# A change to a kernel

A Trainium2 kernel in raw Bass. Each change is traced through the code before it is run; then its result is given, and at the end why.

## The inputs

From the reference program:

~~~python
kernel_name = 'mk_gps_d2_gnn_r8_40cd40'
~~~

The reference program's inputs, by name, type and shape:

~~~text
x: float32 [1250, 512]
src: int32 [40000]
dst: int32 [40000]
edge_attr_8: float32 [40000, 8]
L0_gnn_Wq: float32 [512, 512]
L0_gnn_bq: float32 [512]
L0_gnn_Wk: float32 [512, 512]
L0_gnn_bk: float32 [512]
L0_gnn_Wv: float32 [512, 512]
L0_gnn_bv: float32 [512]
L0_gnn_Wo: float32 [512, 512]
L0_gnn_bo: float32 [512]
L0_gnn_ln_att_g: float32 [512]
L0_gnn_ln_att_b: float32 [512]
L0_gnn_ln_ff_g: float32 [512]
L0_gnn_ln_ff_b: float32 [512]
L0_gnn_W1: float32 [1024, 512]
L0_gnn_b1: float32 [1024]
L0_gnn_W2: float32 [512, 1024]
L0_gnn_b2: float32 [512]
L0_mix_Wq: float32 [512, 8, 64]
L0_mix_bq: float32 [8, 64]
L0_mix_Wk: float32 [512, 8, 64]
L0_mix_bk: float32 [8, 64]
L0_mix_Wv: float32 [512, 8, 64]
L0_mix_bv: float32 [8, 64]
L0_mix_Wo: float32 [8, 64, 512]
L0_mix_bo: float32 [512]
L0_mix_ln1_scale: float32 [512]
L0_mix_ln1_bias: float32 [512]
L0_mix_W1: float32 [512, 256]
L0_mix_b1: float32 [256]
L0_mix_W2: float32 [256, 512]
L0_mix_b2: float32 [512]
L0_mix_ln2_scale: float32 [512]
L0_mix_ln2_bias: float32 [512]
L0_ffn_ln_g: float32 [512]
L0_ffn_ln_b: float32 [512]
L0_ffn_Wq: float32 [512, 512]
L0_ffn_Wk: float32 [512, 512]
L0_ffn_Wv: float32 [512, 512]
L0_ffn_Wo: float32 [512, 512]
L0_ffn_qn_g: float32 [64]
L0_ffn_kn_g: float32 [64]
L0_ffn_gate_W: float32 [512, 8]
L0_ffn_gate_b: float32 [8]
L0_ffn_W1: float32 [8, 512, 256]
L0_ffn_b1: float32 [8, 256]
L0_ffn_W2: float32 [8, 256, 512]
L0_ffn_b2: float32 [8, 512]
L1_gnn_W_gcn: float32 [512, 512]
L1_gnn_b_gcn: float32 [512]
L1_gnn_W_dense: float32 [512, 512]
L1_gnn_b_dense: float32 [512]
L1_mix_w_qkv: float32 [1536, 512]
L1_mix_w_proj: float32 [512, 512]
L1_mix_b_proj: float32 [512]
L1_mix_w_q: float32 [8, 64]
L1_mix_w_k: float32 [8, 64]
L1_ffn_w_q: float32 [512, 512]
L1_ffn_keys: float32 [8, 256, 2, 32]
L1_ffn_weight_down_embed: float32 [8192, 512]
L1_ffn_weight_up_embed: float32 [8192, 512]
~~~

## The kernel

This version passes the check below. Parts that the changes do not touch are left out, as marked.

~~~python
from contextlib import ExitStack
import concourse.bass as bass
from concourse import mybir
ALU = mybir.AluOpType
ACT = mybir.ActivationFunctionType
AX_X = mybir.AxisListType.X
F32 = mybir.dt.float32
I32 = mybir.dt.int32
U32 = mybir.dt.uint32
BF16 = mybir.dt.bfloat16
F16 = mybir.dt.float16
KEY_HIGH = 2048.0
NODES = 1250
TP = 125
TILES = NODES // TP
C = 512
KC = C // 128
HEADS = 8
DH = C // HEADS
PAIRS = HEADS // 2
EDGES = 40000
EP = 128
EC = 320
USED = -(-EDGES // EP)
# ... lines 25 to 30 left out
ROW = HEADS + 1
CELLS = NODES * NODES
TABLE_ROWS = 1564032
# ... lines 34 to 46 left out
SLOT = 5120
def gps_two_layers(nc, d):
    ctx = ExitStack()
    with ctx:
        def sem(name):
            return ctx.enter_context(nc.semaphore(name))
        TOP = 53200
        arena = ctx.enter_context(nc.sbuf_tensor("arena", [128, TOP], F32))
# ... lines 55 to 58 left out
            def take(self, n):
                self.at += n
                assert self.at <= self.end, (self.at, self.end)
                return arena[:, self.at - n:self.at]
        def bank(b, n=1):
            return banks[:, b * BANK:(b + n) * BANK]
# ... lines 65 to 70 left out
        def tok(t, n=1):
            return slice(t * TP, (t + n) * TP)
        X = rows(arena[:, 0:SLOT])
        XN = rows(arena[:, SLOT:2 * SLOT])
        slot = [arena[:, (2 + i) * SLOT:(3 + i) * SLOT] for i in range(4)]
        BIG = 6 * SLOT
        SMALL = 42480
        const = Space(SMALL, TOP)
        ident = const.take(128)
# ... lines 80 to 101 left out
        def link(dve, ins):
            steps["dve"] += 1
            ins.then_inc(s_dve, 1)
            dve.wait_ge(s_dve, steps["dve"])
# ... lines 106 to 109 left out
        def leave_stage(eng, name):
            steps[name] += 1
            eng.drain().then_inc(s_stage, 1)
            eng.wait_ge(s_stage, 3 * steps[name])
        def pass_stage(eng, name):
            steps[name] += 1
            eng.drain().then_inc(s_stage, 1)
# ... lines 117 to 146 left out
        def transpose_tile(dst, src):
            for k in range(KC):
                last = nc.tensor.transpose(dst[:, k, :], src[:, k * 128:(k + 1) * 128], ident[0:TP, 0:TP])
# ... lines 150 to 154 left out
        def unused_products(dst, moving, n):
            for _ in range(n):
                nc.tensor.matmul(dst, ident[0:moving.shape[0], :], moving, start=True, stop=True)
        def load(eng, dst, name, s):
# ... lines 159 to 161 left out
            eng.dma_start(dst, src).then_inc(s, 16)
        EVEN = 112
        def spread(eng, dst, src, s):
            eng.dma_start(dst[0:EVEN], src[0:EVEN]).then_inc(s, 16)
            eng.dma_start(dst[EVEN:TP], src[EVEN:TP]).then_inc(s, 16)
        ZERO_LINE, ZERO_LINES = 576, 8
        zeros = arena[:, BIG:BIG + ZERO_LINE]
        s_table0 = sem("first_of_table_zeroed")
        s_table1 = sem("rest_of_table_zeroed")
        TC = 2 * UP
        TURNS = EC // TC
        KEYS_AT = TOP - 4 * UP * EP
        LINES = 2 * TURNS
# ... lines 175 to 179 left out
        edge = Space(36864, SMALL)
        vals = edge.take(EC * ROW)
        key = edge.take(EC)
        cell = edge.take(EC)
        away = edge.take(EC)
        later = edge.take(2 * EP)
        spill = edge.take(2 * GE)
        repeats = edge.take(TC)
        in_prev, in_next, key2 = (edge.take(UP) for _ in range(3))
        in_even = [edge.take(EP // 2).bitcast(BF16) for _ in range(UP)]
# ... lines 190 to 201 stand in the diff
        parts3 = marks.take((EC + 1) * ROW * 3 // 2 + 1).bitcast(BF16)
        by_part = parts3[:, 3 * ROW:3 * ROW + EC * ROW * 3].rearrange("p (n w) -> p n w", w=3)
        top_keys = Space(KEYS_AT, TOP)
        keyrow = [[top_keys.take(UP * EP) for _ in range(2)] for _ in range(2)]
# ... lines 206 to 212 left out
        s_part = sem("weight_parts_ready")
        s_wide = sem("key_lines_spread")
        s_row = sem("key_rows_copied")
        s_same = sem("equal_keys_marked")
# ... lines 217 to 222 stand in the diff
        s_bias_in = sem("bias_rows_spread")
        s_bias_out = sem("bias_rows_copied")
        def bias_bank(i):
            return bank(BIAS_BANKS[i % 4] if i < MIX_BIASES else 2 + i - MIX_BIASES)
        def spread_bias(pe, i):
            if 4 <= i < MIX_BIASES:
                pe.wait_ge(s_bias_out, i - 3)
            for half in range(2):
                r = 2 * i + half
                last = nc.tensor.matmul(bias_bank(i)[0:TP, half * C // 2:(half + 1) * C // 2],
                                        ident[0:2 * BIASES, r:r + 1].to_broadcast([2 * BIASES, TP]), bias_rows,
                                        start=True, stop=True)
            last.then_inc(s_bias_in, 1)
        def copy_bias(act, i, row):
            act.wait_ge(s_bias_in, i + 1)
            nc.scalar.activation(row[0:TP, :], bias_bank(i)[0:TP, :], ACT.Copy).then_inc(s_bias_out, 1)
        def const_pool(pool):
            nc.gpsimd.memset(zeros, 0.0).then_inc(s_const, 1)
            nc.gpsimd.memset(ident, 0.0)
# ... lines 242 to 247 stand in the diff
            pool.wait_ge(s_const, 2)
            nc.gpsimd.affine_select(out=ident, in_=ident, compare_op=ALU.not_equal, fill=1.0, base=0,
                                    pattern=[[-1, 128]], channel_multiplier=1)
            own = later[0:EP, 0:EP]
            nc.gpsimd.affine_select(out=own, in_=own, compare_op=ALU.is_gt, fill=0.0, base=0,
                                    pattern=[[-1, EP]], channel_multiplier=1).then_inc(s_const, 1)
        def const_sp(sp):
            sp.dma_start(src_i[0:EP, :].bitcast(I32), d["src"]).then_inc(s_sd_in, 16)
            sp.dma_start(dst_i[0:EP, :].bitcast(I32), d["dst"]).then_inc(s_sd_in, 16)
            sp.dma_start(bias_rows, d["L0_bias_rows"]).then_inc(s_sd_in, 16)
            sp.dma_start(bias[0:EP, 0:EC * HEADS], d["edge_attr_8"]).then_inc(s_bias, 16)
            spread(sp, X[0:TP, :, :].rearrange("p t c -> p (t c)"), d["x"], s_x)
        ZERO = EP * ZERO_LINES * ZERO_LINE
        ZERO_PARTS = TABLE_ROWS * ROW // ZERO
        ZERO_REST = (TABLE_ROWS * ROW - ZERO_PARTS * ZERO) // EP
        REST_LINES = 9
        assert EP * ZERO_REST + ZERO_PARTS * ZERO == TABLE_ROWS * ROW and ZERO_REST % REST_LINES == 0
        ZERO_FIRST = 2
        FIRST_ROWS = ZERO_FIRST * ZERO // ROW
        ZEROED_FIRST = 16 * (ZERO_FIRST + 1)
        ZEROED_REST = 16 * (ZERO_PARTS - ZERO_FIRST) + 1
        def zero_part(sp, n, s):
            flat = d["table"].rearrange("r w -> (r w)")
            sp.dma_start(flat[n * ZERO:(n + 1) * ZERO].rearrange("(p r a) -> p r a", p=EP, r=ZERO_LINES),
                         zeros.unsqueeze(1).to_broadcast([EP, ZERO_LINES, ZERO_LINE])).then_inc(s, 16)
        def zero_table(sp):
            sp.wait_ge(s_const, 1)
            flat = d["table"].rearrange("r w -> (r w)")
            for n in range(ZERO_FIRST):
                zero_part(sp, n, s_table0)
            sp.dma_start(flat[ZERO_PARTS * ZERO:TABLE_ROWS * ROW].rearrange("(p r a) -> p r a", p=EP, r=REST_LINES),
# ... lines 279 to 284 left out
        def table_zeroed(eng):
            eng.wait_ge(s_table0, ZEROED_FIRST)
            eng.wait_ge(s_table1, ZEROED_REST)
        def key_rows_act(act):
            act.wait_ge(s_keyT, 2)
            nc.scalar.activation(keysT[:, 0:4 * EP], bank(2), ACT.Copy)
            nc.scalar.activation(keysT[:, 4 * EP:KEY_BLOCKS * EP], bank(4)[:, 0:EP], ACT.Copy).then_inc(s_keyT, 1)
            act.wait_ge(s_wide, 1)
            nc.scalar.activation(keyrow[1][1][0:EP, (UP - 1) * EP:UP * EP], bank(5)[0:EP, 0:EP],
                                 ACT.Copy).then_inc(s_row, 1)
# ... lines 295 to 297 left out
        def spread_key(dst, c):
            b, k = divmod(c % EC, BLOCK_KEYS)
# ... lines 300 to 310 left out
        def copy_row(act, h):
# ... lines 312 to 317 left out
            nc.scalar.activation(keyrow[n % 2][half][0:EP, :], line_bank(h)[0:EP, :], ACT.Copy).then_inc(s_row, 1)
        def edges_dve(dve):
            dve.wait_ge(s_sd_in, 48)
            dve.wait_ge(s_const, 3)
            nc.vector.tensor_copy(key[0:EP, :], dst_i[0:EP, :].bitcast(I32))
            nc.vector.tensor_copy(spill[0:EP, GE:2 * GE], spill[0:EP, 0:GE].bitcast(I32))
            link(dve, nc.vector.tensor_copy(src_f[0:EP, :], src_i[0:EP, :].bitcast(I32)))
            link(dve, nc.vector.scalar_tensor_tensor(out=key[0:EP, :], in0=key[0:EP, :], scalar=float(NODES),
# ... lines 326 to 331 stand in the diff
            by_block = key[0:EP, :].rearrange("p (b c) -> p b c", c=BLOCK_KEYS)
            link(dve, nc.vector.tensor_scalar(key_halves[0:EP, :, 0, :], by_block, 1.0 / KEY_HIGH, None, ALU.mult))
            nc.vector.scalar_tensor_tensor(out=key_halves[0:EP, :, 1, :], in0=key_halves[0:EP, :, 0, :], scalar=-KEY_HIGH,
                                           in1=by_block, op0=ALU.mult, op1=ALU.add).then_inc(s_keyT, 1)
            nc.vector.tensor_tensor(away[0:EP, :].rearrange("p (g c) -> p g c", c=GE),
                                    spill[0:EP, GE:2 * GE].unsqueeze(1).to_broadcast([EP, GROUPS, GE]),
                                    key[0:EP, :].rearrange("p (g c) -> p g c", c=GE), ALU.subtract)
            by_edge = vals[0:EP, :].rearrange("p (c w) -> p c w", w=ROW)
            nc.vector.memset(by_edge[:, :, HEADS:ROW], 1.0)
            nc.vector.tensor_reduce(hmax[0:EP, 0:1], key[0:EP, 0:EARLY * TC], AX_X, ALU.max)
            dve.wait_ge(s_bias, 16)
            by_head = bias[0:EP, 0:EC * HEADS].rearrange("p (c h) -> p h c", h=HEADS)
            nc.vector.tensor_reduce(hmax[0:EP, 1:9], by_head, AX_X, ALU.max).then_inc(s_hstep, 1)
            dve.wait_ge(s_hstep, 2)
            link(dve, nc.vector.tensor_reduce(hmax[0:9, 9:10], bank(0)[0:9, 0:EP], AX_X, ALU.max))
            nc.vector.tensor_scalar(hmax[0:9, 16:24], ident[0:9, 1:9], hmax[0:9, 9:10], None,
                                    ALU.mult).then_inc(s_hstep, 1)
            link(dve, nc.vector.tensor_scalar(hmax[0:1, 32:33], hmax[0:1, 9:10], float(FIRST_ROWS), float(ZEROED_REST),
                                              ALU.is_ge, ALU.mult))
            nc.vector.tensor_scalar(hmax[0:1, 33:34].bitcast(U32), hmax[0:1, 32:33], 1.0, None, ALU.max)
            dve.wait_ge(s_hstep, 4)
            link(dve, nc.vector.tensor_copy(hmax[0:EP, 24:32], bank(1)[0:EP, 0:8]))
            flat = bias[0:EP, 0:EC * HEADS].rearrange("p (c h) -> p c h", h=HEADS)
            nc.vector.tensor_tensor(flat, flat, hmax[0:EP, 24:32].unsqueeze(1).to_broadcast([EP, EC, HEADS]),
                                    ALU.subtract).then_inc(s_hstep, 1)
        def rest_left(dve, w):
            dve.wait_ge(s_part, 4 + 2 * w)
            left = (vals, rest)[w - 1]
            nc.vector.tensor_tensor(rest[0:EP, FIRST_VALS:], left[0:EP, FIRST_VALS:EC * ROW],
                                    by_part[0:EP, FIRST_VALS:, w - 1], ALU.subtract).then_inc(s_part, 1)
        def mark(dve, n):
# ... lines 363 to 369 left out
            for k in range(UP):
# ... lines 371 to 373 left out
                nc.vector.scalar_tensor_tensor(
                    out=in_even[k][0:EP, :], in0=row(2 * k, 1), scalar=key[0:EP, c:c + 1], in1=later[0:EP, 0:EP],
                    op0=ALU.is_equal, op1=ALU.mult, accum_out=repeats[0:EP, 2 * k:2 * k + 1])
                last = nc.vector.scalar_tensor_tensor(
                    out=odd_prev[k][0:EP, :], in0=row(2 * k, 1), scalar=key[0:EP, c + 1:c + 2],
# ... lines 379 to 382 left out
            odd_keys = key[0:EP, cols_n].rearrange("p (k c) -> p k c", c=2)[:, :, 1]
# ... lines 384 to 394 left out
            nc.vector.scalar_tensor_tensor(out=repeats[0:EP, :], in0=repeats[0:EP, :], scalar=0.0,
                                           in1=away[0:EP, cols_n], op0=ALU.is_gt, op1=ALU.mult).then_inc(s_first, 1)
# ... lines 397 to 399 left out
        def settle(dve, n):
            dve.wait_ge(s_sum, n + 1)
            nc.vector.tensor_reduce(total[0:EP, :], sums_bank(n)[0:EP, 0:TC * ROW * 3]
                                    .rearrange("p (n w) -> p n w", w=3), AX_X, ALU.add).then_inc(s_first, 1)
# ... lines 404 to 425 left out
        def weight_part(act, w, first):
# ... lines 427 to 429 left out
            nc.scalar.activation(by_part[0:EP, span, w], (vals, rest)[w > 0][0:EP, span], ACT.Copy).then_inc(s_part, 1)
        def edges_act(act):
# ... lines 432 to 435 left out
            by_edge = vals[0:EP, :].rearrange("p (c w) -> p c w", w=ROW)
# ... lines 437 to 447 left out
        def parts_pool(pool):
            pool.wait_ge(s_hstep, 5)
            need = nc.gpsimd.value_load(hmax[0:1, 33:34].bitcast(U32), min_val=1, max_val=ZEROED_REST)
# ... lines 451 to 456 left out
        def edges_pe(pe):
# ... lines 458 to 468 left out
            nc.tensor.transpose(bank(0)[0:9, 0:EP], hmax[0:EP, 0:9], ident[0:EP, 0:EP]).then_inc(s_hstep, 1)
# ... lines 470 to 479 left out
        def edges_pool(pool):
# ... lines 481 to 483 left out
            for c in range(USED):
                if c == EARLY * TC:
                    pool.wait_ge(s_table1, ZEROED_REST)
                if c % TC == 0:
                    pool.wait_ge(s_group, c // TC + 1)
                if c >= 2:
                    pool.wait_ge(s_scat[c % 2], 16 * (c // 2))
# ... lines 491 to 496 stand in the diff
        wm = Space(4 * SLOT, 6 * SLOT)
        wq_m, wk_m, wv_m = (chunks(wm.take(KC * C), C) for _ in range(3))
        wo_m = chunks(wm.take(KC * C), C)
# ... lines 500 to 640 left out
        def mix_act(act):
            for t in range(TILES + 1):
                if t < TILES:
# ... lines 644 to 646 left out
                    nc.scalar.activation(xT_m[t % 2], chunks(bank(0)[:, :], TP), ACT.Copy).then_inc(m_xT, 1)
# ... lines 648 to 653 left out
                if t >= 1:
                    act.wait_ge(m_tq, t)
                    nc.scalar.activation(qT_m[:, :, tok(t - 1)], chunks(bank(5)[:, :], TP), ACT.Copy).then_inc(m_qT, 1)
# ... lines 657 to 659 left out
            for t in range(TILES):
# ... lines 661 to 663 left out
                nc.scalar.activation(xT_m[t % 2], chunks(bank(4)[:, :], TP), ACT.Copy).then_inc(m_aT, 1)
# ... lines 665 to 667 left out
            def hT(t):
# ... lines 669 to 671 left out
                nc.scalar.activation(xT_m[t % 2], chunks(bank(t % 2)[:, :], TP), ACT.Copy).then_inc(m_hT, 1)
# ... lines 673 to 815 left out
        CH = [(0, 512), (512, 1024), (1024, NODES)]
# ... lines 817 to 826 left out
        fold = Space(BIG, 33792)
        wgd_out, bias_out = chunks(fold.take(KC * C), C), fold.take(C)
# ... lines 829 to 837 left out
        s_fold = sem("folded_weights_stored")
        f_step = sem("fold_step")
# ... lines 840 to 847 left out
        def gnn_sp(sp):
# ... lines 849 to 851 left out
            sp.wait_ge(s_sum, TURNS)
        def gnn_dve(dve):
# ... lines 854 to 866 left out
            for t in range(TILES):
# ... lines 868 to 874 left out
                if t + 2 < TILES:
                    z(t + 2)
                n = GNN_TURN + t
                if t >= 1:
# ... lines 879 to 884 stand in the diff
            nc.vector.memset(eye32, 0.0)
            link(dve, nc.vector.memset(shiftT, 0.0))
            for s in (0, 64):
                nc.vector.tensor_copy(pick[s:s + 8, :, :],
                                      ident[s:s + 8, s:s + 8].unsqueeze(2).to_broadcast([8, HEADS, TP]))
            nc.vector.memset(eye32[:, 0:64:33], 1.0)
            for h in range(HEADS):
                r = 32 * (h % 4) + h // 4
                last = nc.vector.tensor_copy(pick8[:, DH * h:DH * (h + 1)], ident[:, r:r + 1].to_broadcast([128, DH]))
            last.then_inc(g_pick, 1)
            by_part_max = part_max[0:TP, :].rearrange("p (t j e c) -> p t j e c", t=TILES, j=PAIRS, e=2)
            for u, (t, j, a, b) in enumerate(MAX_UNITS):
                dve.wait_ge(g_s, u + 1)
                both = banks[0:TP, 2 * (u % 4) * BANK:(2 * (u % 4) + 2) * BANK].rearrange("p (e n) -> p e n", e=2)
                nc.vector.tensor_reduce(by_part_max[:, t, j, :, u % 3], both[:, :, 0:b - a], AX_X,
                                        ALU.max).then_inc(g_mx, 1)
            dve.wait_ge(g_mx, len(MAX_UNITS))
            link(dve, nc.vector.tensor_reduce(shift_g[0:TP, :], part_max[0:TP, :].rearrange("p (h c) -> p h c", c=3),
                                              AX_X, ALU.max))
# ... lines 904 to 906 left out
        def gnn_act(act):
# ... lines 908 to 920 left out
            for t in range(TILES):
# ... lines 922 to 929 left out
                nc.scalar.activation(qT_g[:, :, tok(t)], chunks(bank(5)[:, :], TP), ACT.Copy, scale=DH ** -0.5)
                nc.scalar.activation(kT_g[:, :, tok(t)], chunks(bank(6)[:, :], TP), ACT.Copy).then_inc(g_qkT, 1)
            act.wait_ge(g_pick, 1)
            act.wait_ge(g_shift, 2)
            for b in range(3):
                n = min(4, TILES - 4 * b)
                for s in (0, 64):
                    last = nc.scalar.activation(
                        shiftT[s:s + 8, 4 * b * TP:(4 * b + n) * TP].rearrange("p (b n) -> p b n", n=TP),
                        bank(b)[0:8, 0:128 * n].rearrange("p (b n) -> p b n", n=128)[:, :, 0:TP], ACT.Copy)
            last.then_inc(g_shift, 1)
            leave_stage(act, "ACT")
        def gnn_pe(pe):
# ... lines 943 to 959 left out
            for t in range(TILES):
                pe.wait_ge(z_cols, t + 1)
                for j, w in enumerate((wq_g, wk_g, wv_g)):
# ... lines 963 to 966 left out
                    if j == 0:
                        if t >= 1:
                            sum_repeats(pe, n - 1)
                        if n < TURNS:
                            spread_line(pe, 2 * n)
                        if t + 1 < TILES:
# ... lines 973 to 982 stand in the diff
                for e in range(2):
                    last = nc.tensor.matmul(bank(2 * (u % 4) + e)[0:TP, 0:b - a],
                                            qT_g[64 * e:64 * e + 64, j, tok(t)], kT_g[64 * e:64 * e + 64, j, a:b],
                                            start=True, stop=True)
                last.then_inc(g_s, 1)
            pe.wait_ge(g_shift, 1)
            for t in range(TILES):
                last = nc.tensor.transpose(bank(t // 4)[0:8, 128 * (t % 4):128 * (t % 4) + TP],
                                           shift_g[0:TP, 8 * t:8 * t + 8], ident[0:TP, 0:TP])
# ... lines 992 to 994 left out
        CHUNK = 2 * TP
        CHUNKS = NODES // CHUNK
        PER = 2 * TILES
        UNITS = CHUNKS * PER
        ADDS = PER - 2
        BLOCKS = CHUNKS * TILES
        RING, PRING = 3, 3
        w2_g = chunks(slot[3], C, HID // 128)
        space = Space(3 * SLOT, 4 * SLOT)
        psum_g = [space.take(PAIRS * 2 * CHUNK).rearrange("p (j n) -> p j n", j=PAIRS) for _ in range(2)]
        w1_most, w1_last = arena[:, 30600:30600 + 3 * HID], space.take(HID)
# ... lines 1006 to 1011 stand in the diff
        P_g = [space.take(4 * CHUNK) for _ in range(PRING)]
        rden = space.take(CHUNK)
        s_tab = [sem(f"table_block_loaded_{i}") for i in range(RING)]
# ... lines 1015 to 1019 left out
        a_p = sem("att_weights_ready")
        a_sum = sem("att_weights_summed")
        a_pv = sem("att_values_added")
# ... lines 1023 to 1033 left out
        def unit_scores(m):
            at = (4 + 2 * (m % 2)) * BANK
            return banks[0:TP, at:at + 2 * BANK].rearrange("p (e n) -> p e n", e=2)[:, :, 0:2 * CHUNK]
        def place(m):
            c, r = divmod(m, PER)
            b, h = divmod(r, 2)
            return c, b, h
        def weights_of(m):
            c, b, h = place(m)
# ... lines 1043 to 1048 stand in the diff
            eng.wait_ge(s_tab[i % RING], 32 * (i // RING + 1))
        def att_sp(sp):
            sp.dma_start(wo_g.rearrange("p k n -> p (k n)"), d["L0_gnn_Wo"]).then_inc(s_wo_g, 16)
            for w, n in ((dense_left, "L1_gnn_W_gcnT"), (dense_right, "L1_gnn_W_dense")):
                sp.dma_start(w.rearrange("p k n -> p (k n)"), d[n]).then_inc(s_fw[0], 16)
# ... lines 1054 to 1066 stand in the diff
                sp.wait_ge(a_cc, i + 1)
                spread(sp, adj_v[c][:, :, tok(b)], count_g[i % 2][0:TP, :, :], s_adj[i % 2])
# ... lines 1069 to 1080 stand in the diff
            sp.wait_ge(a_s, UNITS)
            sp.dma_start(w2_g.rearrange("p k n -> p (k n)"), d["L0_gnn_W2"]).then_inc(s_wf, 16)
            for v in range(2):
                sp.wait_ge(s_adj[v], 32 * BLOCKS // 2)
        def att_dve(dve):
            def inverse(c):
                dve.wait_ge(a_den, c + 1)
                link(dve, nc.vector.tensor_scalar(rden, bank(3)[:, 0:CHUNK], 1e-37, None, ALU.max))
                nc.vector.reciprocal(rden, rden).then_inc(a_r, 1)
            def divide(c, half):
                dve.wait_ge(a_raw, c + 1)
                dve.wait_ge(a_bc, 2 * c + half + 1)
                part = qT_g[:, 2 * half:2 * half + 2, sources(c)]
                nc.vector.tensor_tensor(part, bank(3)[:, 0:2 * CHUNK].rearrange("p (j n) -> p j n", j=2), part,
# ... lines 1095 to 1102 left out
            for m in range(UNITS):
                c, b, h = place(m)
# ... lines 1105 to 1107 left out
                if b == 0:
                    if m == 0:
                        dve.wait_ge(f_step, 5)
                    if c >= 2:
                        dve.wait_ge(a_den, c - 1)
                else:
                    k = m - 2 * (c + 1)
                    if k >= PRING:
                        dve.wait_ge(a_sum, k - PRING + 1)
                        dve.wait_ge(a_pv, k - PRING + 2 * ((k - PRING) // ADDS + 1) + 1)
                dve.wait_ge(a_e, m + 1)
# ... lines 1119 to 1126 stand in the diff
                    for half in range(2):
                        if r == SPREAD[half] + 1:
                            divide(c - 1, half)
                    for u in range(2):
                        if r == OUT[u] + 2:
                            add(c - 1, u)
            inverse(CHUNKS - 1)
            for half in range(2):
                divide(CHUNKS - 1, half)
            for u in range(2):
# ... lines 1137 to 1154 stand in the diff
                nc.scalar.activation(qT_g[:, :, sources(c)].rearrange("p (b j) n -> p b j n", j=2),
                                     banks[:, 0:2 * BANK].rearrange("p (b n) -> p b n", b=2)[:, :, 0:2 * CHUNK]
                                     .rearrange("p b (j n) -> p b j n", j=2), ACT.Copy).then_inc(a_raw, 1)
            def gather(i):
                c, b = divmod(i, TILES)
# ... lines 1160 to 1166 stand in the diff
                if i >= 2:
                    act.wait_ge(s_adj[i % 2], 32 * (i // 2))
                nc.scalar.activation(count_g[i % 2][0:TP, :, :],
                                     bank(2)[0:TP, 0:CHUNK].rearrange("p (u n) -> p u n", u=2),
                                     ACT.Copy).then_inc(a_cc, 1)
            for m in range(UNITS):
                c, b, h = place(m)
# ... lines 1174 to 1188 left out
        def att_pe(pe):
            pe.wait_ge(s_wo_g, 16)
            pe.wait_ge(g_shift, 3)
            def scores(m):
                c, b, h = place(m)
                at = 4 + 2 * (m % 2)
                if m >= 2:
                    pe.wait_ge(a_p, m - 1)
                for s in range(2):
                    for e in range(2):
                        nc.tensor.matmul(bank(at + e)[0:TP, CHUNK * s:CHUNK * (s + 1)],
                                         kT_g[64 * e:64 * e + 64, 2 * h + s, tok(b)],
                                         qT_g[64 * e:64 * e + 64, 2 * h + s, sources(c)],
                                         start=(s == 0), stop=False, skip_group_check=True)
                for s in range(2):
                    for e in range(2):
                        last = nc.tensor.matmul(bank(at + e)[0:TP, CHUNK * s:CHUNK * (s + 1)],
                                                pick[64 * e:64 * e + 64, 2 * (2 * h + s) + e, :],
                                                shiftT[64 * e:64 * e + 64, sources(c)],
                                                start=False, stop=(s == 1), skip_group_check=True)
                last.then_inc(a_s, 1)
            def values(m):
                c, b, h = place(m)
                if b == 0 and h == 0 and c >= 1:
                    pe.wait_ge(a_raw, c)
                pe.wait_ge(a_p, m + 1)
                for s in range(2):
                    for e in range(2):
                        head = 2 * (2 * h + s) + e
                        last = nc.tensor.matmul(
                            bank(h)[64 * e:64 * e + 64, CHUNK * s:CHUNK * (s + 1)],
                            V_g[0:TP, b, DH * head:DH * (head + 1)],
                            weights_of(m)[:, CHUNK * (2 * s + e):CHUNK * (2 * s + e + 1)],
                            start=(b == 0 and s == 0), stop=(b == TILES - 1 and s == 1), skip_group_check=True)
                last.then_inc(a_pv, 1)
            def counts(i):
# ... lines 1225 to 1227 left out
                for u in range(2):
                    last = nc.tensor.transpose(bank(2)[0:TP, u * TP:(u + 1) * TP],
                                               plain_g[i % 2][0:TP, u * TP:(u + 1) * TP], ident[0:TP, 0:TP])
                last.then_inc(a_ct, 1)
            def denominators(c):
                pe.wait_ge(a_sum, ADDS * (c + 1))
                if c >= 1:
                    pe.wait_ge(a_x1, 2 * c)
                for a in range(2):
                    for g in range(4):
                        j, e = divmod(4 * a + g, 2)
                        last = nc.tensor.matmul(bank(3)[32 * g:32 * g + 32, 0:CHUNK], eye32[0:TP, 32 * a:32 * a + 32],
                                                psum_g[c % 2][0:TP, j, CHUNK * e:CHUNK * (e + 1)],
                                                start=(a == 0), stop=(a == 1), tile_position=(0, 32 * g), skip_group_check=True)
                last.then_inc(a_den, 1)
            def spread_inverses(c, half):
# ... lines 1244 to 1247 left out
                for v in range(2):
                    j = 2 * half + v
                    last = nc.tensor.matmul(bank(3)[:, CHUNK * v:CHUNK * (v + 1)], pick8[:, 128 * j:128 * (j + 1)],
                                            rden, start=True, stop=True)
                last.then_inc(a_bc, 1)
            def out(c, u):
                pe.wait_ge(a_at, 2 * c + 2)
                if u == 1:
                    pe.wait_ge(a_x1, 2 * c + 1)
                project(bank(3)[0:TP, :], qT_g[:, :, tok(2 * c + u)], wo_g).then_inc(a_wo, 1)
# ... lines 1258 to 1266 stand in the diff
                r = m % PER
                if m + 2 < UNITS:
                    scores(m + 2)
                values(m)
# ... lines 1271 to 1418 left out
        def fold_sp(sp):
# ... lines 1420 to 1422 left out
            sp.wait_ge(f_step, 8)
            sp.dma_start(d["aq"], aq_out).then_inc(s_fold, 16)
            sp.dma_start(d["wqd"], wqd_out).then_inc(s_fold, 16)
        def fold_dve(dve):
# ... lines 1427 to 1429 left out
            nc.vector.tensor_copy(wq_diag.rearrange("p k h -> p (k h)")[64:128, 1:KC * HEADS:10],
                                  wq_col[64:128, :]).then_inc(f_step, 1)
# ... lines 1432 to 1436 left out
        def fold_dense_pe(pe):
# ... lines 1438 to 1440 left out
            nc.tensor.matmul(bank(0)[0:1, :], ones[0:2, 0:1], both_bias[0:2, :], start=False, stop=True).then_inc(f_step, 1)
            for m in range(1, KC):
                if m == KC - 1:
                    pe.wait_ge(f_step, 2)
                last = fold_part(bank(m), m, dense_left, dense_right)
            last.then_inc(f_step, 1)
            fold_part(bank(0), 0, dense_left, dense_right).then_inc(f_step, 1)
        def fold_dense_act(act):
            act.wait_ge(f_step, 1)
            nc.scalar.activation(bias_out[0:1, :], bank(0)[0:1, :], ACT.Copy).then_inc(f_step, 1)
            act.wait_ge(f_step, 3)
            for m in range(1, KC):
                nc.scalar.activation(wgd_out[:, m, :], bank(m), ACT.Copy)
            act.wait_ge(f_step, 4)
            nc.scalar.activation(wgd_out[:, 0, :], bank(0), ACT.Copy).then_inc(f_step, 1)
        def fold_query_pe(pe, between):
            pe.wait_ge(f_step, 6)
# ... lines 1458 to 1466 left out
            last.then_inc(f_step, 1)
        def fold_query_act(act):
            act.wait_ge(f_step, 7)
            nc.scalar.activation(aq_out, bank(5)[:, 0:KC * HEADS], ACT.Copy)
            nc.scalar.activation(wqd_out, banks[:, 6 * BANK:8 * BANK], ACT.Copy,
                                 scale=1.0 / (1.0 + 1e-5) ** 0.5).then_inc(f_step, 1)
        def ffn_dve(dve):
# ... lines 1474 to 1487 left out
            def squares_summed(t):
                for which in range(2):
                    dve.wait_ge(c_sq, 2 * t + which + 1)
                    n = 2 * t + which
                    nc.vector.tensor_reduce(ss[0:TP, n * HEADS:(n + 1) * HEADS],
                                            sq_c[which][0:TP, :].rearrange("p (h n) -> p h n", h=HEADS),
                                            AX_X, ALU.add).then_inc(c_ss, 1)
# ... lines 1495 to 1573 left out
        def ffn_pe(pe):
            def turn_qk(t):
                for which in range(2):
                    pe.wait_ge(c_n, 2 * t + which + 1)
                    if t == 0:
                        pe.wait_ge(f_step, 8)
# ... lines 1580 to 1649 left out
        def causal_pool(pool):
# ... lines 1651 to 1654 left out
            nc.gpsimd.affine_select(out=own, in_=own, compare_op=ALU.is_ge, fill=NEG, base=0,
                                    pattern=[[-1, TP]], channel_multiplier=1).then_inc(s_const, 1)
# ... lines 1657 to 1670 left out
        def causal_dve(dve):
# ... lines 1672 to 1705 left out
            nc.vector.tensor_copy(pick8_c[0:8, :].rearrange("p (h n) -> p h n", h=HEADS),
                                  ident[0:8, 0:8].unsqueeze(2).to_broadcast([8, HEADS, DH])).then_inc(s_zeroed, 1)
# ... lines 1708 to 1720 left out
        def causal_act(act):
            act.wait_ge(s_fold, 16 * 4)
# ... lines 1723 to 1731 left out
            def copies(p, i):
# ... lines 1733 to 1735 left out
                for e in range(2):
                    n = block_at(p) + 2 * i + e
                    act.wait_ge(b_tp, n + 1)
                    nc.scalar.activation(
                        pT_c[e][0:TP, b0:b1, :], bank(4 + e)[0:TP, 0:128 * (b1 - b0)]
                        .rearrange("p (b n) -> p b n", n=128)[:, :, 0:TP], ACT.Copy).then_inc(b_pt, 1)
            def values_out(t):
                act.wait_ge(b_pv, values_at(PAIRS * (t + 1)))
                nc.scalar.activation(aT_c, chunks(bank(6)[:, :], TP), ACT.Copy).then_inc(b_act, 1)
            def inverses(t):
                act.wait_ge(b_pe, 4 * t + TURNED)
                nc.scalar.activation(rT_c[0:HEADS, 0:TP], bank(7)[0:HEADS, 0:TP], ACT.Copy).then_inc(b_act, 1)
            def projected(t):
                act.wait_ge(b_pe, 4 * t + PROJECTED)
                nc.scalar.activation(yT[:, :, tok(t)], chunks(bank(7)[:, :], TP), ACT.Copy).then_inc(b_act, 1)
# ... lines 1751 to 1769 left out
        def causal_pe(pe):
# ... lines 1771 to 1804 left out
            def turn_inverses(t):
# ... lines 1806 to 1808 left out
                nc.tensor.transpose(bank(7)[0:HEADS, 0:TP], rden_c[0:TP, :], ident[0:TP, 0:TP]).then_inc(b_pe, 1)
# ... lines 1810 to 2120 left out
        def l1_sp(sp):
            sp.wait_ge(s_fold, 16 * 4)
            sp.dma_start(wgd_n.rearrange("p k n -> p (k n)"), d["wgd"]).then_inc(s_wn, 16)
# ... lines 2124 to 2127 left out
            sp.dma_start(bias_n, d["l1_bias"][0].partition_broadcast(128)).then_inc(s_wn, 16)
# ... lines 2129 to 2217 left out
        def l1_act(act):
# ... lines 2219 to 2222 left out
            for r in range(2):
                for j, (a, b) in enumerate(CH):
                    act.wait_ge(o_pe, 10 * r + j + 1)
                    nc.scalar.activation(lg_n[:, a:b], bank(5 + j)[0:STRIPS, 0:b - a], ACT.Copy).then_inc(o_act, 1)
# ... lines 2227 to 2242 left out
        def turned_row(act, n):
            act.wait_ge(n_tz, n + 1)
            t = n % TILES
            nc.scalar.activation(xnT[:, :, tok(t)], chunks(bank(n % 2), TP), ACT.Copy).then_inc(n_zT, 1)
# ... lines 2247 to 2251 left out
        def l1_pe(pe):
            pe.wait_ge(s_wn, 16 * 9)
            def h(t):
                if t >= 2:
                    pe.wait_ge(n_hs, t - 1)
                project(bank(t % 2)[0:TP, :], xnT[:, :, tok(t)], wgd_n).then_inc(n_hd, 1)
# ... lines 2258 to 2351 left out
        def last_pool(pool):
            pool.wait_ge(s_stage, L1_STAGE)
            for t in range(TILES):
# ... lines 2355 to 2360 left out
                nc.gpsimd.tensor_copy(f0_p[t % 2][0:TP, :], i0_p[t % 2][0:TP, :].bitcast(U32)).then_inc(p_ps, 1)
# ... lines 2362 to 2415 left out
        def last_dve(dve):
# ... lines 2417 to 2478 left out
            def largest_numbers(t):
                dve.wait_ge(p_ps, number(t))
                nc.vector.tensor_reduce(fmax_p[t % 2][0:TP, :], by_head(f0_p[t % 2], TOPK), AX_X, ALU.max).then_inc(p_dv, 1)
# ... lines 2482 to 2561 left out
        def last_act(act):
# ... lines 2563 to 2567 left out
            def copy_rows(t):
# ... lines 2569 to 2571 left out
                nc.scalar.activation(zT_p[t % 2], chunks(bank(0), TP), ACT.Copy).then_inc(p_zT, 1)
            def copy_queries(t):
# ... lines 2574 to 2576 left out
                nc.scalar.activation(qT_p[t % 2], chunks(bank(1), TP, 2), ACT.Copy, scale=bn_scale).then_inc(p_qT, 1)
# ... lines 2578 to 2584 left out
            def scale_tile(t):
# ... lines 2586 to 2588 left out
                nc.scalar.activation(y_p[0:TP, :], tile_bank(t), ACT.Copy, scale=dinv[0:TP, t:t + 1]).then_inc(p_ao, 1)
            def copy_out(t):
# ... lines 2591 to 2593 left out
                nc.scalar.activation(o_p[0:TP, :], bank(3)[0:TP, :], ACT.Copy).then_inc(p_ao, 1)
# ... lines 2595 to 2776 left out
def scratch(nc, d):
    d["table"] = nc.dram_tensor("edge_table", (TABLE_ROWS, ROW), F32).ap()
    d["adj"] = nc.dram_tensor("adjacency", (NODES, NODES), F32).ap()
    d["wgd"] = nc.dram_tensor("gcn_dense_weights", (128, KC * C), F32).ap()
    d["aq"] = nc.dram_tensor("global_query_weights", (128, KC * HEADS), F32).ap()
    d["wqd"] = nc.dram_tensor("expert_down_weights", (128, KC * KEYS), F32).ap()
    d["l1_bias"] = nc.dram_tensor("l1_bias", (1, C), F32).ap()
# ... lines 2784 to 2851 left out
~~~

## The check

Each version is built for the chip and then run in the instruction-level simulator with its race detector on. The run must end, and the outputs must be finite and agree with the reference within bounds. A version can fail by a data race, a semaphore race, a deadlock, NaN or inf, wrong values, a read of memory that it has not written, or a refusal by the build. The simulator fills memory that was never written with NaN and refuses most reads of bytes that still belong to an earlier tile.

## Change 1, to the kernel above

~~~diff
--- before.py
+++ after.py
@@ -190,12 +190,15 @@
         odd_prev = [edge.take(EP // 2).bitcast(BF16) for _ in range(UP)]
         odd_next = [edge.take(EP).bitcast(BF16) for _ in range(UP + 1)]
         total = edge.take(TC * ROW)
+        pair_of = edge.take(EC // 2).bitcast(BF16)
+        pairs_needed = edge.take(4)
         early = Space(2 * SLOT, 3 * SLOT)
         bias = early.take(EC * HEADS)
         src_i, dst_i, src_f = (early.take(EC) for _ in range(3))
         key_halves = early.take(EC).bitcast(F16).rearrange("p (b w c) -> p b w c", b=KEY_BLOCKS, w=2)
         ident16 = early.take(EP // 2).bitcast(F16)
         hmax = early.take(48)
+        pair_i = early.take(EC + 2)
         rest = arena[:, 2 * SLOT:2 * SLOT + EC * ROW]
         FIRST_VALS = PART_TURNS * TC * ROW
         marks = Space(3 * SLOT, 4 * SLOT)
@@ -217,6 +220,7 @@
         s_first = sem("rows_of_repeats_ready")
         s_sum = sem("repeats_summed")
         s_group = sem("turn_done")
+        s_need = sem("columns_needed_step")
         s_scat = [sem(f"columns_scattered_{v}") for v in range(2)]
         MIX_BIASES, BIASES = 9, 13
         BIAS_BANKS = (3, 5, 6, 7)
@@ -242,6 +246,7 @@
             nc.gpsimd.memset(ones, 1.0).then_inc(s_table1, 1)
             nc.gpsimd.iota(spill[0:EP, 0:GE].bitcast(I32), pattern=[[EP, GE]], base=CELLS + PADS + 1,
                            channel_multiplier=1)
+            nc.gpsimd.iota(pair_i[0:EP, :].bitcast(I32), pattern=[[1, EC // 2 + 1], [0, 2]], base=1, channel_multiplier=0)
             nc.gpsimd.memset(parts3[:, 0:3 * ROW], 0.0)
             nc.gpsimd.memset(odd_next[UP], 0.0)
             nc.gpsimd.memset(later, 1.0).then_inc(s_const, 1)
@@ -326,6 +331,7 @@
                                                      in1=src_f[0:EP, :], op0=ALU.mult, op1=ALU.add))
             nc.vector.tensor_scalar(key[0:EP, :], key[0:EP, :], 1.0, None, ALU.add).then_inc(s_key, 1)
             nc.vector.tensor_copy(ident16, ident)
+            nc.vector.tensor_copy(pair_of[0:EP, :], pair_i[0:EP, 1:EC + 1].bitcast(I32))
             nc.vector.tensor_scalar(key_pick[0:BLOCK_KEYS, :], ident[0:BLOCK_KEYS, 0:BLOCK_KEYS], KEY_HIGH, None, ALU.mult)
             nc.vector.tensor_copy(key_pick[BLOCK_KEYS:128, :], ident[BLOCK_KEYS:128, BLOCK_KEYS:128])
             dve.wait_ge(s_key, 1)
@@ -491,6 +497,32 @@
                 pool.indirect_dma_start(
                     d["table"], bass.IndirectOffsetOnAxis(ap=cell[0:EP, c:c + 1].bitcast(U32), axis=0),
                     vals[0:EP, c * ROW:(c + 1) * ROW], None, compute_op=ALU.add).then_inc(s_scat[c % 2], 16)
+        SOON_TILES = 8
+        SOON_KEY = float(SOON_TILES * TP * NODES + 1)
+        ALL_EVEN, ALL_ODD = 16 * -(-USED // 2), 16 * (USED // 2)
+        needed_even, needed_odd = (pairs_needed[0:1, 2 + v:3 + v].bitcast(U32) for v in range(2))
+        def count_columns_dve(dve):
+            link(dve, nc.vector.scalar_tensor_tensor(out=away[0:EP, 0:USED], in0=key[0:EP, 0:USED], scalar=SOON_KEY,
+                                                     in1=pair_of[0:EP, 0:USED], op0=ALU.is_lt, op1=ALU.mult))
+            nc.vector.tensor_reduce(pairs_needed[0:EP, 0:1], away[0:EP, 0:USED], AX_X, ALU.max).then_inc(s_need, 1)
+        def turn_columns_pe(pe):
+            pe.wait_ge(s_need, 1)
+            nc.tensor.matmul(bank(7)[0:1, 256:256 + EP], pairs_needed[0:EP, 0:1], ident[0:EP, 0:EP],
+                             start=True, stop=True).then_inc(s_need, 1)
+        def needed_columns_dve(dve):
+            dve.wait_ge(s_need, 2)
+            link(dve, nc.vector.tensor_reduce(pairs_needed[0:1, 0:1], bank(7)[0:1, 256:256 + EP], AX_X, ALU.max))
+            link(dve, nc.vector.tensor_scalar(pairs_needed[0:1, 1:2], pairs_needed[0:1, 0:1], 16.0, 1.0, ALU.mult, ALU.max))
+            nc.vector.tensor_scalar(needed_even, pairs_needed[0:1, 1:2], float(ALL_EVEN), None, ALU.min).then_inc(s_need, 1)
+            nc.vector.tensor_scalar(needed_odd, pairs_needed[0:1, 1:2], float(ALL_ODD), None, ALU.min).then_inc(s_need, 1)
+        def soon_filled(sp):
+            sp.wait_ge(s_need, 4)
+            even = nc.sync.value_load(needed_even, min_val=1, max_val=ALL_EVEN)
+            odd = nc.sync.value_load(needed_odd, min_val=1, max_val=ALL_ODD)
+            sp.wait_ge(s_scat[0], even)
+            sp.wait_ge(s_scat[1], odd)
+            for v in range(2):
+                sp.wait_ge(s_scat[v], 16 * (CLEAR // 2))
         def table_filled(eng):
             eng.wait_ge(s_scat[0], 16 * -(-USED // 2))
             eng.wait_ge(s_scat[1], 16 * (USED // 2))
@@ -879,6 +911,10 @@
                     settle(dve, n - 1)
                 if n < TURNS:
                     mark(dve, n)
+                if n == TURNS - 1:
+                    count_columns_dve(dve)
+                if n == TURNS:
+                    needed_columns_dve(dve)
             for t in range(TILES):
                 nc.vector.tensor_tensor(XN[0:TP, t, :], XN[0:TP, t, :], bo_g[0:TP, :], ALU.add)
             nc.vector.memset(pick, 0.0)
@@ -973,10 +1009,13 @@
                             turn(t + 1)
                     if j == 1 and n < TURNS:
                         spread_line(pe, 2 * n + 1)
+                    if j == 1 and n == TURNS:
+                        turn_columns_pe(pe)
                 after(t)
             pe.wait_ge(g_qkT, TILES)
             pe.wait_ge(g_ev, 3 * TILES)
             pe.wait_ge(s_group, TURNS)
+            pe.wait_ge(s_need, 3)
             for u, (t, j, a, b) in enumerate(MAX_UNITS):
                 if u >= 4:
                     pe.wait_ge(g_mx, u - 3)
@@ -1006,6 +1045,10 @@
         w1_g = [w1_most[:, k * HID:(k + 1) * HID] for k in range(3)] + [w1_last]
         space = Space(33792, SMALL)
         ring = [space.take(CHUNK * ROW).rearrange("p (n w) -> p n w", w=ROW) for _ in range(RING)]
+        aside = arena[:, BIG:BIG + CHUNK * ROW].rearrange("p (n w) -> p n w", w=ROW)
+        CLEAR = 160
+        assert 33792 + 2 * CHUNK * ROW <= 36864 + CLEAR * ROW
+        DVE_SUMS = 8
         count_g = [space.take(CHUNK).rearrange("p (u n) -> p u n", u=2) for _ in range(2)]
         space = Space(BUF, BUF + 4616)
         plain_g = [space.take(CHUNK) for _ in range(2)]
@@ -1043,6 +1086,8 @@
             if b == 0:
                 return psum_g[c % 2][0:TP, 2 * h:2 * h + 2, :].rearrange("p s n -> p (s n)")
             return P_g[(m - 2 * (c + 1)) % PRING][0:TP, :]
+        def edge_block(i):
+            return aside if i < TILES and i % RING == RING - 1 else ring[i % RING]
         def sources(c):
             return slice(c * CHUNK, (c + 1) * CHUNK)
         def block_loaded(eng, i):
@@ -1054,13 +1099,20 @@
             sp.dma_start(both_bias[0:2, :], d["L1_bias_rows"]).then_inc(s_fw[0], 16)
             sp.dma_start(bg_col, d["L1_gnn_b_gcn"]).then_inc(s_fw[0], 16)
             sp.wait_ge(s_stage, 6)
-            table_filled(sp)
+            soon_filled(sp)
             table = d["table"][1:CELLS + 1, :].rearrange("(s n) w -> s n w", n=NODES)
             adj_v = d["adj"].rearrange("(c u p) n -> c p u n", u=2, p=TP)
             def load_block(i):
                 c, b = divmod(i, TILES)
-                spread(sp, ring[i % RING][0:TP, :, :], table[tok(b), sources(c), :], s_tab[i % RING])
+                if i == SOON_TILES:
+                    table_filled(sp)
+                spread(sp, edge_block(i)[0:TP, :, :], table[tok(b), sources(c), :], s_tab[i % RING])
             for i in range(RING):
+                if i == RING - 1:
+                    sp.wait_ge(f_step, 5)
+                    sp.dma_start(d["wgd"], wgd_out.rearrange("p k n -> p (k n)")).then_inc(s_fold, 16)
+                    sp.dma_start(d["l1_bias"], bias_out[0:1, :]).then_inc(s_fold, 16)
+                    sp.wait_ge(s_fold, 32)
                 load_block(i)
             for i in range(BLOCKS):
                 c, b = divmod(i, TILES)
@@ -1069,12 +1121,7 @@
                 if i + RING < BLOCKS:
                     sp.wait_ge(a_p, 2 * (i + 1))
                     load_block(i + RING)
-                if i == TILES:
-                    sp.wait_ge(f_step, 5)
-                    sp.dma_start(d["wgd"], wgd_out.rearrange("p k n -> p (k n)")).then_inc(s_fold, 16)
-                    sp.dma_start(d["l1_bias"], bias_out[0:1, :]).then_inc(s_fold, 16)
                 if i == 2 * TILES:
-                    sp.wait_ge(s_fold, 32)
                     sp.dma_start(w1_most, d["L0_gnn_W1"][:, 0:3 * HID]).then_inc(s_wf, 16)
                 if i == 3 * TILES:
                     sp.dma_start(w1_last, d["L0_gnn_W1"][:, 3 * HID:4 * HID]).then_inc(s_wf, 16)
@@ -1119,8 +1166,10 @@
                 nc.vector.tensor_tensor(
                     weights_of(m).rearrange("p (s e n) -> p s e n", s=2, e=2),
                     unit_scores(m).rearrange("p e (s n) -> p s e n", s=2),
-                    ring[(c * TILES + b) % RING][0:TP, :, 4 * h:4 * h + 4].rearrange("p n (s e) -> p s e n", s=2),
+                    edge_block(c * TILES + b)[0:TP, :, 4 * h:4 * h + 4].rearrange("p n (s e) -> p s e n", s=2),
                     ALU.mult).then_inc(a_p, 1)
+                if 2 <= m - 1 < 2 + DVE_SUMS:
+                    sum_weights(nc.vector, dve, m - 1)
                 if c >= 1:
                     if r == DEN + 2:
                         inverse(c - 1)
@@ -1137,18 +1186,19 @@
                 add(CHUNKS - 1, u)
             dve.wait_ge(a_x1, TILES)
             leave_stage(dve, "DVE")
+        def sum_weights(ops, eng, m):
+            c, b, h = place(m)
+            eng.wait_ge(a_p, m + 1)
+            if b == 1:
+                eng.wait_ge(a_pv, m - 1)
+            else:
+                eng.wait_ge(a_sum, m - 2 * (c + 1) - 1)
+            total_p = psum_g[c % 2][0:TP, 2 * h:2 * h + 2, :].rearrange("p s n -> p (s n)")
+            ops.tensor_tensor(total_p, total_p, weights_of(m), ALU.add).then_inc(a_sum, 1)
         def att_pool(pool):
-            for m in range(UNITS):
-                c, b, h = place(m)
-                if b == 0:
-                    continue
-                pool.wait_ge(a_p, m + 1)
-                if b == 1:
-                    pool.wait_ge(a_pv, m - 1)
-                else:
-                    pool.wait_ge(a_sum, m - 2 * (c + 1) - 1)
-                total_p = psum_g[c % 2][0:TP, 2 * h:2 * h + 2, :].rearrange("p s n -> p (s n)")
-                nc.gpsimd.tensor_tensor(total_p, total_p, weights_of(m), ALU.add).then_inc(a_sum, 1)
+            for m in range(2 + DVE_SUMS, UNITS):
+                if place(m)[1]:
+                    sum_weights(nc.gpsimd, pool, m)
         def att_act(act):
             def copied(c):
                 act.wait_ge(a_pv, PER * (c + 1))
@@ -1160,7 +1210,7 @@
                 block_loaded(act, i)
                 if i >= 2:
                     act.wait_ge(a_ct, i - 1)
-                nc.scalar.activation(plain_g[i % 2][0:TP, :], ring[i % RING][0:TP, :, HEADS], ACT.Copy,
+                nc.scalar.activation(plain_g[i % 2][0:TP, :], edge_block(i)[0:TP, :, HEADS], ACT.Copy,
                                      accum_out=degree_parts[0:TP, CHUNKS * b + c:CHUNKS * b + c + 1]).then_inc(a_ca, 1)
             def count_out(i):
                 act.wait_ge(a_ct, i + 1)
@@ -1258,9 +1308,8 @@
             scores(0)
             scores(1)
             fold_dense_pe(pe)
-            table_filled(pe)
             pe.wait_ge(f_step, 5)
-            for n in range(7):
+            for n in range(3):
                 nc.tensor.matmul(bank(3)[0:TP, :], ident[0:TP, 0:TP], V_g[0:TP, n, :], start=True, stop=True)
             for m in range(UNITS):
                 c, b, h = place(m)
~~~

### Trace

1. The diff in order.
- Hunk 1: `pair_of`, `pairs_needed` in `edge`; `pair_i` in `early`.
- Hunks 2-4: semaphore `s_need`; an iota into `pair_i` on GpSimd; a VectorE copy to `pair_of`.
- Hunk 5: `count_columns_dve`, `turn_columns_pe` (bank 7, columns 256 to 384), `needed_columns_dve`, and `soon_filled`, with register waits on `s_scat`.
- Hunks 6, 7: their calls at n = TURNS-1 and n = TURNS, and `pe.wait_ge(s_need, 3)`.
- Hunks 8, 9: `aside`, `CLEAR`, `DVE_SUMS`, `edge_block`.
- Hunks 10, 11: SP waits for some columns, then all at block 8; the fold stores move before block 2.
- Hunks 12-14: `sum_weights` runs on VectorE for m = 2 to 9 and on GpSimd from 10; ACT reads `edge_block`.
- Hunk 15: PE loses `table_filled` and four filler matmuls.

2. Space. `early` holds 2560 + 960 + 320 + 64 + 48 + 322 = 4274 of 5120 words. `rest` covers its first 2880 words, and `pair_i` starts at 3952, so they do not overlap. In `edge` (5616 words), the fixed takes are 2880 + 960 + 256 = 4096. UP is left out; one-bank lines of `UP * EP` suggest 4, giving 8 + 12 + 256 + 256 + 640 + 72 = 1244. With the new 164 that is 5504 plus 2*GE. The spill rows lie within the 1532 table rows past CELLS, so GE is at most 11, for 5526 words. It fits under that reading.

3. Is the column count right? The iota gives 161*2 = 322 values 1,1,2,2,...; the slice from 1 gives c=0→1, c=1→2, c=2→2, c=3→3. Even column c needs c/2+1 even columns, and odd c needs (c+1)/2 odd ones; the value covers both. The maximum of 161 is exact in bf16. The iota precedes the last two of the increments that `dve.wait_ge(s_const, 3)` collects, and each Q7 core keeps its own order. The key bound 8*125*1250+1 covers table tiles 0 to 7, and 16*pairs is capped at 2512 and 2496. The count is conservative.

4. Are the `s_need` steps ordered? VectorE raises it to 1, PE to 2, then VectorE to 3 and 4; each waits for the one before, and SP waits for 4. The matmul takes `pairs_needed` [128,1] against ident, giving [1,128]. PE's wait for 3 covers the linked read of bank 7. `sum_repeats(pe, n - 1)` runs unguarded, so n reaches exactly TURNS at t = 9. The bank of `sums_bank` is left out; whether `settle(39)` reads bank 7 beside this matmul cannot be decided. The Trainium skill's PSUM page would make a shared bank a collision, but no printed line shows one.

5. Can early loads overwrite `vals`? Ring slots are 250*9 = 2250 words: slot 0 is 33792 to 36042, slot 1 ends at 38292. `vals` starts at 36864, so 1428 words overlap; CLEAR = 160 columns frees 1440. Slot 2 would reach further, and blocks 2, 5 and 8 go to `aside`. Block 11, the first in slot 2, follows `table_filled` at block 8. This closes.

6. Is `aside` free? It spans 30720 to 32970, over `wgd_out` (to 32768) and part of `bias_out`. SP waits for `f_step` 5, stores both and waits `s_fold` 32 before block 2. Later `w1_most` loads at i = 20, after waits that cover blocks 0 to 9. The four fold stores still sum to 64. This is ordered by the printed waits.

7. Can reading table tiles race with remaining scatters? The remaining columns hold keys beyond tile 7 or spill rows, and each parity has one scatter in flight, because pool waits `16 * (c // 2)` before the next. Register waits therefore cannot be filled by a mixture. The passing code already scatters beside zeroing of other rows, so disjoint rows are treated as such.

8. Does VectorE deadlock on its own sums? At loop m = 5, k = 3, it waits `a_sum` 1; sum(2) was issued at loop 3. At m = 10 it waits for 6; sums 2 to 8 have been issued, seven of them. For sum(2), `a_pv` 1 needs values(0), which needs only `a_p` 1 after the earlier scores. At m = 13 the wait is 9, so GpSimd must finish the scatters first, and those do not depend on attention. No cycle appears.

9. How does `a_sum` pass from VectorE to GpSimd? VectorE's sums are m = 2..9, intended as values 1..8. In loop m = 10 VectorE issues the multiply, raising `a_p` to 11, and only then issues `sum_weights(nc.vector, dve, 9)`.
GpSimd starts at m = 10: `eng.wait_ge(a_p, m + 1)` is 11, and `eng.wait_ge(a_sum, m - 2 * (c + 1) - 1)` is 10 - 2 - 1 = 7. Value 7 is sum(8), of the same h = 0. Neither wait covers sum(9).

10. Is sum(9) ordered before sum(10) elsewhere? `a_p` 11 fires when the multiply completes, before sum(9). Value 7 comes from sum(8). The scatters in GpSimd's stream do not wait on `a_sum`. So sum(9) on VectorE and sum(10) on GpSimd are unordered, and both increment `a_sum`. The Trainium skill's overview says engines are independent processors synchronised only through semaphores.

11. Who waits for 8? GpSimd at m = 11 waits 11 - 2 - 1 = 8, meaning sum(9), the previous addition to the h = 1 half of `psum_g[0]`. Taken alone, that count can be met by values 1..7 plus GpSimd's own sum(10), with sum(9) unfinished. VectorE's wait at m = 12 (k = 10) is also `a_sum` 8, and its target is likewise sum(9). Then sum(11) could read and write `total_p` that VectorE is still updating. In practice GpSimd may arrive late because of scatters, but that is timing, not an order.

12. The remainder. Removing `table_filled(pe)` loses no data wait: PE reads the plain copies made by ACT. Three fillers write bank 3 with start=True, as before.

13. Ranking. The `a_sum` handover at 8 is a wait that two unordered increments can meet, and is shown by printed lines. The data overlap on `psum_g` follows from it. The bank 7 question rests on unseen lines. The forecast is a semaphore race.

Verdict before the run: it fails with a semaphore race (chance of passing: 27 in 100).

### Result

The version failed with a semaphore race.

~~~text
SemaphoreRace: DVE (I-7239) waits for semaphore $178 att_weights_summed >= 8, which can be met by DVE (I-7231) (incremented it to 8) and also by Pool (I-1862) (incremented it to 9): on hardware the wait may pass after either.
~~~

## Trying a fix

Steps 9 to 11 found it: DVE's wait for `att_weights_summed` >= 8 targets sum(9), DVE's increment to 8, but Pool's sum(10) increment, to 9, is unordered with it. Pool must wait for all `DVE_SUMS` before its first sum, which orders both halves of `psum_g`.

~~~diff
--- before.py
+++ after.py
@@ -1197,4 +1197,5 @@
             ops.tensor_tensor(total_p, total_p, weights_of(m), ALU.add).then_inc(a_sum, 1)
         def att_pool(pool):
+            pool.wait_ge(a_sum, DVE_SUMS)
             for m in range(2 + DVE_SUMS, UNITS):
                 if place(m)[1]:
~~~

Only DVE can supply counts 1 to 8, so Pool's first increment now follows them all, and later waits for 7 or 8 are safe. No cycle arises: sum(9) is issued in loop m = 10 and needs nothing from Pool's sums, while DVE first needs count 9 at m = 13. The remaining risk is a later fault hidden so far, such as scatters beside early table loads or left-out space totals. Chance of passing: 84 in 100.

The patched version passed the check.

The run confirms that the wait before `att_pool`'s loop removes the race and leaves no other fault that the check finds; the patched version was not run on a chip. It cures the fault. GpSimd gives up the possible overlap of sum(10) with sum(9), which work on different halves of `psum_g[0]`. The same wait inside `sum_weights` for m = 10 would serve too.

## Why change 1 failed

An increment that a wait did not count is safe if it is ordered after the wait or after the increments counted, and for the reported wait Pool's increment to 9 is neither; this is how the check judges a wait for at least a count. Before the change, GpSimd alone issued every sum, so the counts came in one order.

Chip harm is unclear and was not tried. sum(11) also waits `a_p` 12, raised by multiply 11 behind sum(9) in VectorE's FIFO queue; the Trainium skill's Vector engine page measured one intervening op removing a same-engine stale read. The reported wait guards `P_g[1]`, which sum(9) reads and multiply 12 overwrites; both are on VectorE, with multiply 11 between them. Wrong data therefore looks unlikely in both places.

The trace in hindsight. Step 9 decided it, with step 10 and step 11's count at m = 12, which is the reported wait.

Step 11 goes too far in "could read and write `total_p` that VectorE is still updating": sum(11) waits `a_p` 12, whose multiply is queued on VectorE after sum(9), so the wait on 8 is not its sole guard. Step 13's "The data overlap on `psum_g` follows from it" fails likewise: the count alone does not establish it.

Step 4's "each waits for the one before" does not hold for the increment to 4: `needed_odd` has no wait for the increment to 3, and only VectorE's queue order puts it second. Both follow the wait for 2, and SP waits for 4, so nothing fails there.

Step 2 rested on a guessed UP, and step 4 left the left-out bank of `sums_bank` open. The patched version passed with those lines unchanged, so the space and bank 7 doubts close for the check. Step 6's order for `aside` also passed there. None of this settles the chip.

To carry over. When a change splits the increments of one counting semaphore between two engines, check each wait near the handover: it is safe if every increment that it does not count is ordered after the wait or after the increments that it counts. Ordering the second engine's first increment after the first engine's last one, as here, is one sufficient way; ordering it only after the operand it reads need not be enough.
